# A change to a kernel

A Trainium2 kernel in Tile for eight cores. Each change is traced through the code before it is run; then its result is given, and at the end why.

## The inputs

From the reference program:

~~~python
kernel_name = 'mk_flamingo_gated_d1_seqx_r4_ed6da2'
~~~

The reference program's inputs, by name, type and shape, before any split over the cores:

~~~text
x: bfloat16 [8, 512, 512]
ctx_2048: bfloat16 [8, 1601, 512]
g_xattn: bfloat16 [1]
g_ffn: bfloat16 [1]
L0_xattn_wq: bfloat16 [512, 512]
L0_xattn_bq: bfloat16 [512]
L0_xattn_wkv: bfloat16 [1024, 512]
L0_xattn_bkv: bfloat16 [1024]
L0_xattn_wp: bfloat16 [512, 512]
L0_xattn_bp: bfloat16 [512]
L0_ffn_gate_w: bfloat16 [32, 512]
L0_ffn_gate_bias: bfloat16 [32]
L0_ffn_w1: bfloat16 [32, 512, 256]
L0_ffn_w2: bfloat16 [32, 256, 512]
L0_ffn_w3: bfloat16 [32, 512, 256]
L0_ffn_shared_gate: bfloat16 [512, 512]
L0_ffn_shared_up: bfloat16 [512, 512]
L0_ffn_shared_down: bfloat16 [512, 512]
~~~

## The kernel

This version passes the check below. Parts that the changes do not touch are left out, as marked.

~~~python
import numpy as np
import concourse.bass as bass
import concourse.tile as tile
from concourse import mybir
BF = mybir.dt.bfloat16
F16 = mybir.dt.float16
F32 = mybir.dt.float32
I32 = mybir.dt.int32
U32 = mybir.dt.uint32
ALU = mybir.AluOpType
ACTF = mybir.ActivationFunctionType
AX = mybir.AxisListType
PSUM = bass.MemoryType.PSUM
GROUPS = [list(range(8))]
MAGIC = 12582912.0
M = 1601
MT = 13
LAST = M - 12 * 128
NP = 6
LAG = 3
BG = 4
TW = 4
SHIFT = 10.0
ALLAX = ("core_a", "core_b", "hbm")
def input_shard_spec():
    return {
        "x": (ALLAX, None, None),
        "ctx_2048": (ALLAX, None, None),
        "L0_ffn_w1": (ALLAX, None, None),
        "L0_ffn_w2": (ALLAX, None, None),
        "L0_ffn_w3": (ALLAX, None, None),
    }
def mrows(i):
    return 128 if i < 12 else LAST
def kernel(tc, ins, outs):
    nc = tc.nc
    V, A, G, T, SY = nc.vector, nc.scalar, nc.gpsimd, nc.tensor, nc.sync
    out = outs[0]
    ms_cm = tc.manual_schedule(engines={mybir.EngineType.PE, mybir.EngineType.SP})
    ms_cm.__enter__()
    cst_cm = tc.tile_pool(name="cst", bufs=1)
    cst = cst_cm.__enter__()
    wk_cm = tc.tile_pool(name="wk", bufs=2)
    wk = wk_cm.__enter__()
    sm_cm = tc.tile_pool(name="sm", bufs=4)
    sm = sm_cm.__enter__()
    att_cm = tc.tile_pool(name="att", bufs=1)
    att = att_cm.__enter__()
    ap_cm = tc.tile_pool(name="ap", bufs=2, reuse_waits="tile")
    ap = ap_cm.__enter__()
    hd_cm = tc.tile_pool(name="hd", bufs=1)
    hd = hd_cm.__enter__()
    cin = ins["ctx_2048"][0, :, :]
    xs = cst.tile([128, 4, 512], BF, name="xs")
    xin = ins["x"].rearrange("b (t p) c -> p (b t) c", p=128)
    wq = hd.tile([128, 4, 512], BF, name="wq")
    wqin = ins["L0_xattn_wq"].rearrange("(t p) c -> p t c", p=128)
    wqT = att.tile([128, 4, 512], BF, name="wqT", tag="wqT")
    wq0 = att.tile([128, 4, 256], BF, name="wq0")
    wk0 = att.tile([128, 4, 256], BF, name="wk0")
    wkvT = att.tile([128, 4, 1024], BF, name="wkvT", tag="wkvT")
    ctxT = att.tile([128, 4, MT * 128], BF, name="ctxT", tag="ctxT")
    wkvin = ins["L0_xattn_wkv"]
    ctx = hd.tile([128, 4, 512], BF, name="ctx")
    wkv = hd.tile([128, 512], BF, name="wkv")
    SY.dma_start(out=xs[:, 0, :], in_=xin[:, 0, :])
    A.dma_start(out=wq[:, 0, :], in_=wqin[:, 0, :])
    SY.dma_start(out=wkv[:], in_=wkvin[0:128, :])
    SY.dma_start(out=ctx[:], in_=cin[0:512, :].rearrange("(t p) c -> p t c", p=128))
    SY.dma_start(out=xs[:, 1:4, :], in_=xin[:, 1:4, :])
    SY.dma_start(out=wq[:, 1:4, :], in_=wqin[:, 1:4, :])
    for k in range(4):
        SY.dma_start_transpose(out=wkvT[:, k, 128:1024], in_=wkvin[128:1024, k * 128:(k + 1) * 128])
    for k in range(4):
        SY.dma_start_transpose(out=ctxT[:, k, 512:1600], in_=cin[512:1600, k * 128:(k + 1) * 128])
    bqc = cst.tile([128, 4], BF, name="bqc")
    gg = cst.tile([128, 2], BF, name="gg")
    with nc.allow_non_contiguous_dma(reason="bias columns"):
        A.dma_start(out=bqc[:], in_=ins["L0_xattn_bq"][:].rearrange("(t p) -> p t", p=128))
    with nc.allow_non_contiguous_dma(reason="last row"):
        SY.dma_start(out=ctxT[:, :, 1600:1601], in_=cin[1600:1601, :].rearrange("o (k p) -> p k o", p=128))
    bvb = cst.tile([128, 512], BF, name="bvb")
    SY.dma_start(out=bvb[:], in_=ins["L0_xattn_bkv"][512:1024].unsqueeze(0).to_broadcast([128, 512]))
    SY.dma_start(out=gg[:, 0:1], in_=ins["g_xattn"][:].unsqueeze(0).to_broadcast([128, 1]))
    SY.dma_start(out=gg[:, 1:2], in_=ins["g_ffn"][:].unsqueeze(0).to_broadcast([128, 1]))
    bpb = cst.tile([128, 512], BF, name="bpb")
    SY.dma_start(out=bpb[:], in_=ins["L0_xattn_bp"][:].unsqueeze(0).to_broadcast([128, 512]))
    gbb = cst.tile([128, 32], BF, name="gbb")
    SY.dma_start(out=gbb[:], in_=ins["L0_ffn_gate_bias"][:].unsqueeze(0).to_broadcast([128, 32]))
    wp = hd.tile([128, 4, 512], BF, name="wp")
    SY.dma_start(out=wp[:], in_=ins["L0_xattn_wp"].rearrange("(t p) c -> p t c", p=128))
    gw = cst.tile([32, 512], BF, name="gw")
    SY.dma_start(out=gw[:], in_=ins["L0_ffn_gate_w"][:, :])
    nshift = cst.tile([128, 1], F32, name="nshift")
    V.memset(nshift[:], -SHIFT)
    warm = cst.tile([128, 1], F32, name="warm")
    A.activation(warm[:], nshift[:], ACTF.Exp)
    magic = cst.tile([128, 1], F32, name="magic")
    V.memset(magic[:], MAGIC)
    Di = cst.tile([128, 128], I32, name="Di")
    G.iota(Di[:], pattern=[[1, 128]], base=0, channel_multiplier=-1)
    mhalf = cst.tile([128, 1], F32, name="mhalf")
    G.memset(mhalf[:], -0.5)
    D = cst.tile([128, 128], BF, name="D")
    V.tensor_copy(D[:], Di[:])
    ident = cst.tile([128, 128], BF, name="ident")
    V.tensor_single_scalar(ident[:], D[:], 0.0, op=ALU.is_equal)
    ident32 = cst.tile([128, 128], F32, name="ident32")
    V.tensor_copy(ident32[:], ident[:])
    ones32 = cst.tile([128, 128], F32, name="ones32")
    G.memset(ones32[:], 1.0)
    tri = cst.tile([128, 128], BF, name="tri")
    ones = cst.tile([128, 128], BF, name="ones")
    it32i = cst.tile([128, 32], I32, name="it32i")
    G.iota(it32i[:], pattern=[[1, 32]], base=0, channel_multiplier=0)
    it32 = cst.tile([128, 32], F32, name="it32")
    pid = G.partition_id()
    rowi = cst.tile([128, 1], I32, name="rowi")
    G.iota(rowi[:], pattern=[[0, 1]], base=0, channel_multiplier=1)
    rowf = cst.tile([128, 1], F32, name="rowf")
    zt = cst.tile([128, 128], BF, name="zt")
    dup = cst.tile([128, 2, 2, 2, 32], F32, name="dup")
    for pp_ in range(2):
        V.tensor_copy(dup[:, pp_], ident32[:, 64 * pp_:64 * pp_ + 64].rearrange("x (a d) -> x a d", d=32).unsqueeze(2).to_broadcast([128, 2, 2, 32]))
    lowi = cst.tile([128, 1], I32, name="lowi")
    V.tensor_single_scalar(lowi[:], rowi[:], 32, op=ALU.bitwise_and)
    nlow = cst.tile([128, 1], F32, name="nlow")
    V.tensor_copy(nlow[:], lowi[:])
    V.tensor_single_scalar(nlow[:], nlow[:], -1.0 / 32.0, op=ALU.mult)
    sb2 = cst.tile([128, 8, 2], F32, name="sb2")
    ggf = cst.tile([128, 2], F32, name="ggf")
    tg = cst.tile([128, 2], F32, name="tg")
    tgfh = cst.tile([128, 1], F32, name="tgfh")
    hall = nc.dram_tensor("hall", [4, 8, 128, 512], BF)
    yall = nc.dram_tensor("yall", [4096 + 128, 512], BF)
    tabi = cst.tile([128, 8, 8], I32, name="tabi")
    G.iota(tabi[:], pattern=[[1, 8], [-1, 8]], base=0, channel_multiplier=0)
    tab = cst.tile([128, 8, 8], F32, name="tab")
    m8 = cst.tile([128, 8], F32, name="m8")
    rbi = cst.tile([128, 8, 4], I32, name="rbi")
    G.iota(rbi[:], pattern=[[128, 8], [1024, 4]], base=0, channel_multiplier=0)
    rbt = cst.tile([128, 32], F32, name="rbt")
    ohA = cst.tile([128, 4, 4, 32], F32, name="ohA")
    lpA = cst.tile([128, 4, 4], F32, name="lpA")
    wA = cst.tile([128, 4, 4], F32, name="wA")
    rbA = cst.tile([128, 4, 4], F32, name="rbA")
    flag = cst.tile([128, 1], I32, name="flag")
    nbad = cst.tile([128, 1], F32, name="nbad")
    rzA = cst.tile([128, 4, 4, 4], F32, name="rzA")
    srcf = cst.tile([128, 4], F32, name="srcf")
    it128 = cst.tile([128, 128], BF, name="it128")
    idacc = cst.tile([128, 64], BF, name="idacc")
    sgw = cst.tile([128, 32], F32, name="sgw")
    amq = cst.tile([128, 4, 4], F32, name="amq")
    pidf = cst.tile([128, 1], F32, name="pidf")
    def tg_prep():
        G.memset(ones[:], 1.0)
        G.memset(zt[:], 0.0)
        for k in range(4):
            SY.dma_start(out=yall[4096:4224, k * 128:(k + 1) * 128], in_=zt[:])
        G.tensor_single_scalar(tab[:], tabi[:], 0, op=ALU.is_gt)
        G.tensor_copy(m8[:], tab[:, bass.ds(pid, 1), :].rearrange("p o b -> p (o b)"))
        G.tensor_copy(rbt[:], rbi[:].rearrange("p a b -> p (a b)"))
        V.tensor_reduce(out=pidf[:], in_=m8[:], axis=AX.X, op=ALU.add)
        for t in range(4):
            G.tensor_single_scalar(srcf[:, t:t + 1], pidf[:], 8.0 * t, op=ALU.add)
        G.tensor_single_scalar(tri[:], D[:], 0.0, op=ALU.is_gt)
        G.tensor_copy(it32[:], it32i[:])
        G.tensor_copy(rowf[:], rowi[:])
        V.tensor_single_scalar(it128[:], D[:], rowf[:], op=ALU.add)
        G.tensor_copy(ggf[:], gg[:])
        A.activation(tg[:], ggf[:], ACTF.Tanh)
        G.tensor_single_scalar(tgfh[:], tg[:, 1:2], 0.5, op=ALU.mult)
    def run(*gens):
        gens = list(gens)
        while gens:
            for gn in list(gens):
                try:
                    next(gn)
                except StopIteration:
                    gens.remove(gn)
    def g_stats(src, tagp, res):
        st = sm.tile([128, 6], F32, name="st", tag="st" + tagp)
        V.bn_stats(st[:], src)
        yield
        mv = sm.tile([128, 2], F32, name="mv", tag="mv" + tagp)
        V.bn_aggr(mv[:], st[:])
        yield
        ve = sm.tile([128, 1], F32, name="ve", tag="ve" + tagp)
        V.tensor_single_scalar(ve[:], mv[:, 1:2], 1e-5, op=ALU.add)
        rstd = sm.tile([128, 1], F32, name="rstd", tag="rs" + tagp)
        G.tensor_tensor(out=rstd[:], in0=ve[:], in1=mhalf[:], op=ALU.pow)
        yield
        res["ln"] = (mv, rstd)
    def layer_stats(src, tagp):
        r = {}
        run(g_stats(src, tagp, r))
        return r["ln"]
    def round_clamp(src, inv, dst, eng):
        r1 = wk.tile([128, 512], F32, name="r1", tag="r1")
        if eng is A:
            A.activation(r1[:], src, ACTF.Identity, scale=inv, bias=magic[:])
        else:
            eng.tensor_scalar(out=r1[:], in0=src, scalar1=inv, scalar2=MAGIC, op0=ALU.mult, op1=ALU.add)
        for _ in range(1 if eng is V else 3):
            yield
        V.tensor_scalar(out=dst, in0=r1[:], scalar1=-MAGIC, scalar2=127.0, op0=ALU.add, op1=ALU.min)
        yield
    def diag_of(s):
        sdg = sm.tile([128, 128], F32, name="sdiag", tag="sdiag", bufs=4)
        V.tensor_single_scalar(sdg[:], ident32[:], s, op=ALU.mult)
        return sdg
    def g_quant(src, tagp, res):
        am = sm.tile([128, 1], F32, name="am", tag="am" + tagp)
        V.tensor_reduce(out=am[:], in_=src, axis=AX.X, op=ALU.max, apply_absolute_value=True)
        for _ in range(1):
            yield
        V.tensor_single_scalar(am[:], am[:], 127.0 * 1e-8, op=ALU.max)
        yield
        inv = sm.tile([128, 1], F32, name="inv", tag="inv" + tagp)
        V.reciprocal(inv[:], am[:])
        yield
        V.tensor_single_scalar(inv[:], inv[:], 127.0, op=ALU.mult)
        s = sm.tile([128, 1], F32, name="s", tag="s" + tagp)
        V.tensor_single_scalar(s[:], am[:], 1.0 / 127.0, op=ALU.mult)
        yield
        res["q"] = (s, inv)
    def quant_scale(src, tagp):
        r = {}
        run(g_quant(src, tagp, r))
        return r["q"]
    def weight_scale(wt, o0, o1, s, inv, tagp):
        n = o1 - o0
        am = sm.tile([128, n], F32, name="am", tag="wam" + tagp, bufs=1)
        for o in range(o0, o1):
            V.tensor_reduce(out=am[:, o - o0:o - o0 + 1], in_=wt[:, o, :], axis=AX.X, op=ALU.max, apply_absolute_value=True)
            yield
        sh = sm.tile([128, n], BF, name="wsh", tag="wsh" + tagp, bufs=1)
        lo = sm.tile([128, n], F32, name="wlo", tag="wlo" + tagp, bufs=1)
        r = sm.tile([128, n], F32, name="wr", tag="wr" + tagp, bufs=1)
        V.tensor_single_scalar(s, am[:], 1.0 / 127.0, op=ALU.mult)
        yield
        for it in range(2):
            V.tensor_copy(sh[:], s)
            yield
# ... lines 246 to 258 left out
        f = sm.tile([128, n], F32, name="wf", tag="wf" + tagp, bufs=1)
# ... lines 260 to 271 left out
    q2 = att.tile([128, 8, 512], F16, name="q2", tag="q2")
    KT2 = att.tile([128, 8, MT * 128], F16, name="KT2", tag="KT2")
    Va = att.tile([128, MT, 16, 33], F16, name="Va", tag="Va")
    xqT = att.tile([128, 4, 512], BF, name="xqT", tag="xqT")
    sxb = att.tile([128, 512], F32, name="sxb")
    wpT = cst.tile([128, 4, 512], BF, name="wpT")
    swp = cst.tile([128, 512], F32, name="swp")
    gwT = cst.tile([128, 4, 32], F32, name="gwT")
    swq = cst.tile([128, 4, 2], F32, name="swq")
    V.tensor_copy(swq[:, :, 1], bqc[:])
    invq = cst.tile([128, 4], F32, name="invq")
    swpc = cst.tile([128, 4], F32, name="swpc")
    invp = cst.tile([128, 4], F32, name="invp")
    osb = [None] * 4
    base = cst.tile([128, 4, 512], F32, name="base")
    selb = cst.tile([128, 4, 32], BF, name="selb")
    ps_cm = tc.tile_pool(name="ps", bufs=2, space=PSUM)
    ps = ps_cm.__enter__()
    pS_cm = tc.tile_pool(name="pS", bufs=2, space=PSUM)
    pS = pS_cm.__enter__()
    pA_cm = tc.tile_pool(name="pA", bufs=2, space=PSUM)
    pA = pA_cm.__enter__()
    def transpose4(src_fn, dst, rows=128, eng=None, clamp=False):
        pt = ps.tile([128, 4, 128], src_fn(0).dtype, name="pt", tag="m")
        for k in range(4):
            T.transpose(pt[:, k, :rows], src_fn(k), ident[:rows, :rows])
        if clamp:
            V.tensor_single_scalar(dst, pt[:, :, :rows], -127.0, op=ALU.max)
        elif eng is A:
            A.copy(dst, pt[:, :, :rows])
        else:
            V.tensor_copy(dst, pt[:, :, :rows])
    def bcast_row(sdg, dst, scalar=None):
        psx = ps.tile([128, 128], F32, name="psx", tag="m")
        T.matmul(psx[:], ones32[:], sdg[:], start=True, stop=True)
        if scalar is None:
            V.tensor_copy(dst, psx[:])
        else:
            V.tensor_single_scalar(dst, psx[:], scalar, op=ALU.mult)
    pre = {}
    def wq_pre(o0, o1, eng):
        yield from weight_scale(wq, o0, o1, swq[:, o0:o1, 0], invq[:, o0:o1], "q%d" % o0)
        for o in range(o0, o1):
            wqd = wk.tile([128, 512], BF, name="wqd", tag="wqd%d" % o, bufs=1)
            yield from round_clamp(wq[:, o, :], invq[:, o:o + 1], wqd[:], eng)
            pre["wq", o] = wqd
            yield
    def wq_prep(o):
# ... lines 320 to 322 left out
        pt = ps.tile([128, 4, 128], BF, name="pt", tag="m")
# ... lines 324 to 329 left out
        pd = ps.tile([128, 2, 2], F32, name="pd", tag="m")
# ... lines 331 to 333 left out
    def wp_pre():
        yield from weight_scale(wp, 0, 4, swpc[:], invp[:], "p")
        for o in range(4):
            wpd = wk.tile([128, 512], BF, name="wpd", tag="wpd%d" % o, bufs=1)
            yield from round_clamp(wp[:, o, :], invp[:, o:o + 1], wpd[:], G)
            pre["wp", o] = (wpd, diag_of(swpc[:, o:o + 1]))
            yield
    def wp_prep(o):
        bg_done("pwp")
        wpd, sdg = pre["wp", o]
        transpose4(lambda k: wpd[:, k * 128:(k + 1) * 128], wpT[:, :, o * 128:(o + 1) * 128], clamp=True)
        bcast_row(sdg, swp[:, o * 128:(o + 1) * 128], tg[:, 0:1])
    def x_pre(t, eng):
        r = {}
        yield from g_stats(xs[:, t, :], "x", r)
        mv, rstd = r["ln"]
        xn = wk.tile([128, 512], F32, name="xn", tag="xn")
        V.tensor_scalar(out=xn[:], in0=xs[:, t, :], scalar1=mv[:, 0:1], scalar2=rstd[:], op0=ALU.subtract, op1=ALU.mult)
        yield
        yield from g_quant(xn[:], "x", r)
        s, inv = r["q"]
        xq = wk.tile([128, 512], BF, name="xq", tag="xq", bufs=4)
        yield from round_clamp(xn[:], inv[:], xq[:], eng)
        pre["x", t] = (diag_of(s[:]), xq)
    def x_prep(t):
        if t:
            bg_done("px%d" % t)
        sdg, xq = pre["x", t]
        transpose4(lambda k: xq[:, k * 128:(k + 1) * 128], xqT[:, :, t * 128:(t + 1) * 128], clamp=True)
        bcast_row(sdg, sxb[:, t * 128:(t + 1) * 128])
    def dup_cols(dst, src):
        dv = dst.rearrange("p k (h r d) -> p k h r d", r=2, d=32)
        for r in range(2):
            V.tensor_copy(dv[:, :, :, r, :], src.rearrange("p k (h d) -> p k h d", d=32))
    def q_dup(pr, t0, t1):
        n = (t1 - t0) * 128
        pq = ps.tile([128, 512], F32, name="pq", tag="m")
        for k in range(4):
            T.matmul(pq[:, :n], wq0[:, k, pr * 128:(pr + 1) * 128], xqT[:, k, t0 * 128:t1 * 128], start=(k == 0), stop=(k == 3))
        qf = wk.tile([128, 512], F32, name="qf", tag="qf", bufs=1)
        V.scalar_tensor_tensor(out=qf[:, :n], in0=pq[:, :n], scalar=sb2[:, pr, 0:1], in1=sxb[:, t0 * 128:t1 * 128], op0=ALU.mult, op1=ALU.mult)
        qh = wk.tile([128, 512], F16, name="qh", tag="qh")
        V.tensor_single_scalar(qh[:, :n], qf[:, :n], sb2[:, pr, 1:2], op=ALU.add)
        V.scalar_tensor_tensor(out=qf[:, :n], in0=qh[:, :n], scalar=nlow[:], in1=qf[:, :n], op0=ALU.mult, op1=ALU.add)
        V.tensor_single_scalar(q2[:, pr, t0 * 128:t1 * 128], qf[:, :n], sb2[:, pr, 1:2], op=ALU.add)
    def q_proj(g, t0, t1):
        n = (t1 - t0) * 128
        pq = ps.tile([128, 512], F32, name="pq", tag="m")
        for k in range(4):
            T.matmul(pq[:, :n], wqT[:, k, g * 128:(g + 1) * 128], xqT[:, k, t0 * 128:t1 * 128], start=(k == 0), stop=(k == 3))
        qf = wk.tile([128, 512], F32, name="qf", tag="qf", bufs=1)
        V.scalar_tensor_tensor(out=qf[:, :n], in0=pq[:, :n], scalar=swq[:, g, 0:1], in1=sxb[:, t0 * 128:t1 * 128], op0=ALU.mult, op1=ALU.mult)
        qh = wk.tile([128, 2, 512], F16, name="qh", tag="qh2")
        V.tensor_single_scalar(qh[:, 0, :n], qf[:, :n], swq[:, g, 1:2], op=ALU.add)
        V.scalar_tensor_tensor(out=qh[:, 1, :n], in0=qf[:, :n], scalar=swq[:, g, 1:2], in1=qh[:, 0, :n], op0=ALU.add, op1=ALU.subtract)
        for h in range(4):
            for r in range(2):
                p0 = 64 * (h % 2) + 32 * r
                SY.dma_start(out=q2[p0:p0 + 32, 2 * g + h // 2, t0 * 128:t1 * 128], in_=qh[32 * h:32 * h + 32, r, :n])
    def k_dup(pr, c, eng=None):
        n = 512 if c < 3 else LAST
        pk = ps.tile([128, 512], F32, name="pk", tag="m")
        for k in range(4):
            T.matmul(pk[:, :n], wk0[:, k, pr * 128:(pr + 1) * 128], ctxT[:, k, c * 512:c * 512 + n], start=(k == 0), stop=(k == 3))
        (A.copy if eng is A else V.tensor_copy)(KT2[:, pr, c * 512:c * 512 + n], pk[:, :n])
    ktg = {}
    def k_proj(g, c):
        n = 512 if c < 3 else LAST
        if c == 0:
            ktg[g] = att.tile([128, MT * 128], F16, name="KTg", tag="KTg", bufs=1)
        pk = ps.tile([128, 512], F32, name="pk", tag="m")
# ... lines 405 to 407 left out
        if c == 3:
            for h in range(4):
                for r in range(2):
                    p0 = 64 * (h % 2) + 32 * r
                    SY.dma_start(out=KT2[p0:p0 + 32, 2 * g + h // 2, 0:M], in_=ktg[g][32 * h:32 * h + 32, 0:M])
    def v_proj(g, c):
        mts = list(range(c * 4, min(c * 4 + 4, MT)))
        r = 128 if c < 3 else LAST
        pv = ps.tile([128, 4, 128], F32, name="pv", tag="m")
        for j, i in enumerate(mts):
            for k in range(4):
                T.matmul(pv[:r, j, :], ctxT[:, k, i * 128:i * 128 + r], wkvT[:, k, 512 + g * 128:512 + (g + 1) * 128], start=(k == 0), stop=(k == 3))
        n = len(mts)
        (A.copy if g == 0 else V.tensor_copy)(Va[:r, c * 4:c * 4 + n, g * 4:g * 4 + 4, 0:32], pv[:r, 0:n, :].rearrange("p j (h d) -> p j h d", d=32))
    SCALE = 1.0 / float(np.sqrt(32.0))
    side = []
    done = set()
    def add(tag, fn, *args):
        side.append((tag, fn, args))
    def pop():
        if side:
            tag, fn, args = side.pop(0)
            fn(*args)
            done.add(tag)
    def need(*tags):
        for tag in tags:
            while tag not in done:
                assert side, tag
                pop()
    def base_prep():
        tbp = wk.tile([128, 512], F32, name="tbp", tag="xn")
        V.tensor_single_scalar(tbp[:], bpb[:], tg[:, 0:1], op=ALU.mult)
        for t in range(4):
            V.tensor_tensor(out=base[:, t, :], in0=xs[:, t, :], in1=tbp[:], op=ALU.add)
    mw = {}
    def gw_prep():
        transpose4(lambda k: gw[:, k * 128:(k + 1) * 128], gwT[:], rows=32)
        pw = ps.tile([128, 32], F32, name="pw", tag="m")
        for k in range(4):
            T.matmul(pw[:], ones32[:], gwT[:, k, :], start=(k == 0), stop=(k == 3))
        V.tensor_copy(sgw[:], pw[:])
    def expert_tiles():
        mw["w"] = (att.tile([128, 4, 4, 256], BF, name="w1", tag="wkvT"), mw["pool"].tile([128, 4, 2, 512], BF, name="w2", tag="w2"),
                   att.tile([128, 4, 4, 256], BF, name="w3", tag="ctxT"))
        w1, w2, w3 = mw["w"]
        for e in range(4):
            SY.dma_start(out=w1[:, e], in_=ins["L0_ffn_w1"][e].rearrange("(k p) f -> p k f", p=128))
            SY.dma_start(out=w3[:, e], in_=ins["L0_ffn_w3"][e].rearrange("(k p) f -> p k f", p=128))
            SY.dma_start(out=w2[:, e], in_=ins["L0_ffn_w2"][e].rearrange("(k p) f -> p k f", p=128))
    def expert_weights():
        hd_cm.__exit__(None, None, None)
        mw["cm"] = tc.tile_pool(name="mw", bufs=1)
        mw["pool"] = mw["cm"].__enter__()
        expert_tiles()
        sh["sd"] = mw["pool"].tile([128, 4, 512], BF, name="sd")
        SY.dma_start(out=sh["sd"][:], in_=ins["L0_ffn_shared_down"].rearrange("(t p) c -> p t c", p=128))
    def ffn_weights():
        sh["sg"] = att.tile([128, 4, 512], BF, name="sg", tag="xqT")
        sh["su"] = att.tile([128, 4, 512], BF, name="su", tag="wqT")
        for n in ("sg", "su"):
            SY.dma_start(out=sh[n][:], in_=ins["L0_ffn_shared_" + {"sg": "gate", "su": "up"}[n]].rearrange("(t p) c -> p t c", p=128))
    sh = {}
    def run_(fn, *a):
        run(fn(*a))
    pt = ps.tile([128, 4, 128], BF, name="pt", tag="m")
# ... lines 473 to 488 left out
    def bg(tag, gn):
        bgs.append([tag, gn])
# ... lines 491 to 503 left out
    def bg_done(tag):
        while tag not in done:
            assert bgs, tag
            bg_step(1)
    def chain(*items):
        for tag, gn in items:
            yield from gn
            done.add(tag)
    bg("A", chain(("px1", x_pre(1, G)), ("px3", x_pre(3, G))))
# ... lines 513 to 540 left out
    def qtag(g, qt):
        if g == 0:
            return "q01" if qt else None
        return "q%d0" % g
    units = []
# ... lines 546 to 552 left out
    def unit_S(u):
# ... lines 554 to 556 left out
        if g or c:
            need("kd%d" % g if g else "k0%d" % c)
        mts = list(range(c * 4, min(c * 4 + 4, MT)))
        r = 128 if c < 3 else LAST
        S = pS.tile([128, 2, 512], F32, name="S", tag="S")
        for j, mi in enumerate(mts):
# ... lines 563 to 566 left out
    def unit_exp(u):
        g, qt, c, pair = u
        n = (min(c * 4 + 4, MT) - c * 4) * 128
        r = 128 if c < 3 else LAST
        S = live[u]
        P = ap.tile([128, 2, 512], F16, name="P", tag="P", bufs=NP)
        A.activation(P[:r, :, :n], S[:r, :, :n], ACTF.Exp, scale=SCALE, bias=nshift[:r, :])
        live[u] = P
    def unit_AV(u):
        g, qt, c, pair = u
        need("v%d%d" % (g, c))
        mts = list(range(c * 4, min(c * 4 + 4, MT)))
        r = 128 if c < 3 else LAST
        if c == 0 and pair == 0:
            avs[(g, qt)] = pA.tile([128, 4, 33], F32, name="av", tag="av")
        av = avs[(g, qt)]
        P = live.pop(u)
# ... lines 584 to 588 left out
        if c == 3 and pair == 1:
            if osb[qt] is None:
                osb[qt] = ap.tile([128, 512], F32, name="osb", tag="osb%d" % qt, bufs=1)
# ... lines 592 to 598 left out
    def tail(t):
        z = zs.setdefault(t, {})
        yield from g_quant(amq[:, t, :], "o", z)
        s, inv = z["q"]
        z["s"] = s
        oq = ap.tile([128, 512], BF, name="oq", tag="oq", bufs=1)
        yield from round_clamp(osb[t][:], inv[:], oq[:], V)
        z["oq"] = oq
        for _ in range(TW):
            yield
        oq = z["oq"]
        z["oqT"] = ap.tile([128, 4, 128], BF, name="oqT", tag="oqT", bufs=1)
        transpose4(lambda k: oq[:, k * 128:(k + 1) * 128], z["oqT"][:], clamp=True)
        yield
        for _ in range(TW):
            yield
        po = ps.tile([128, 512], F32, name="po", tag="m")
        for k in range(4):
            T.matmul(po[:], z["oqT"][:, k, :], wpT[:, k, :], start=(k == 0), stop=(k == 3))
        xt = wk.tile([128, 512], F32, name="xt", tag="xn")
# ... lines 619 to 624 left out
        for _ in range(TW - 2):
            yield
        ph = ps.tile([128, 4, 128], F32, name="ph", tag="m")
        for k in range(4):
            T.transpose(ph[:, k, :], x1[:, k * 128:(k + 1) * 128], ident32[:])
        hT32 = ap.tile([128, 4, 128], F32, name="hT32", tag="hT32", bufs=1)
        st = sm.tile([128, 6], F32, name="st", tag="sth")
# ... lines 632 to 635 left out
        mv = sm.tile([128, 2], F32, name="mv", tag="mvh")
        V.bn_aggr(mv[:], st[:])
        yield
        ve = sm.tile([128, 1], F32, name="ve", tag="veh")
        V.tensor_single_scalar(ve[:], mv[:, 1:2], 1e-5, op=ALU.add)
        rstd = sm.tile([128, 1], F32, name="rstd", tag="rsh")
        G.tensor_tensor(out=rstd[:], in0=ve[:], in1=mhalf[:], op=ALU.pow)
        nm = sm.tile([128, 1], F32, name="nmh", tag="nmh")
        V.tensor_single_scalar(nm[:], mv[:, 0:1], -1.0, op=ALU.mult)
        for _ in range(TW - 1):
            yield
        pg = ps.tile([128, 32], F32, name="pg", tag="m")
        for k in range(4):
            T.matmul(pg[:], hT32[:, k, :], gwT[:, k, :], start=(k == 0), stop=(k == 3))
        hr = sm.tile([128, 1], F32, name="hr", tag="hrh")
        V.tensor_single_scalar(hr[:], rstd[:], 0.5, op=ALU.mult)
        yield
        sc = sm.tile([128, 32], F32, name="sc", tag="sc")
# ... lines 654 to 656 left out
        hb = z.get("hb") or ap.tile([128, 512], BF, name="hb", tag="hb%d" % t, bufs=1)
# ... lines 658 to 664 left out
        scb = sm.tile([128, 32], F32, name="scb", tag="scb")
        V.tensor_tensor(out=scb[:], in0=sc[:], in1=gbb[:], op=ALU.add)
        yield
        srt = sm.tile([128, 4, 8], F32, name="srt", tag="srt")
        for gi in range(4):
            V.max(out=srt[:, gi, :], in_=scb[:, gi * 8:(gi + 1) * 8])
        gs = sm.tile([128, 8], F32, name="gs", tag="gs")
# ... lines 672 to 675 left out
        gsr = sm.tile([128, 8], F32, name="gsr", tag="gsr")
        V.max(out=gsr[:], in_=gs[:])
        yield
        gix = sm.tile([128, 8], U32, name="gix", tag="gix")
        V.max_index(out=gix[:], in_max=gsr[:], in_values=gs[:])
        yield
        gixf = sm.tile([128, 2], F32, name="gixf", tag="gixf")
        V.tensor_copy(gixf[:], gix[:, 0:2])
        yield
        gm = sm.tile([128, 2, 4], F32, name="gm", tag="gm")
        V.tensor_tensor(out=gm[:], in0=it32[:, 0:4].unsqueeze(1).to_broadcast([128, 2, 4]), in1=gixf[:].unsqueeze(2).to_broadcast([128, 2, 4]), op=ALU.is_equal)
        yield
        gmask = sm.tile([128, 4], F32, name="gmask", tag="gmask")
        V.tensor_tensor(out=gmask[:], in0=gm[:, 0, :], in1=gm[:, 1, :], op=ALU.add)
        yield
        tmp = sm.tile([128, 32], F32, name="tmp", tag="tmp")
        V.tensor_tensor(out=tmp[:].rearrange("p (g e) -> p g e", e=8), in0=scb[:].rearrange("p (g e) -> p g e", e=8), in1=gmask[:].unsqueeze(2).to_broadcast([128, 4, 8]), op=ALU.mult)
        yield
        tv = sm.tile([128, 8], F32, name="tv", tag="tv")
        V.max(out=tv[:], in_=tmp[:])
        yield
        tix = sm.tile([128, 8], U32, name="tix", tag="tix")
        V.max_index(out=tix[:], in_max=tv[:], in_values=tmp[:])
        yield
        tixf = sm.tile([128, 4], F32, name="tixf", tag="tixf")
# ... lines 701 to 707 left out
        rk = sm.tile([128, 4, 32, 2], BF, name="rk", tag="rk", bufs=1)
# ... lines 709 to 712 left out
        for _ in range(TW):
            yield
        oh, sc = z["oh"], z["sc"]
        pp = ps.tile([128, 32], F32, name="pp", tag="m")
        for u in range(t + 1):
            T.matmul(pp[:], tri[:] if u == t else ones[:], selb[:, u, :], start=(u == 0), stop=(u == t))
        pk = sm.tile([128, 4, 32], F32, name="pk2", tag="pk2", bufs=1)
        V.tensor_tensor(out=pk[:], in0=oh, in1=pp[:].unsqueeze(1).to_broadcast([128, 4, 32]), op=ALU.mult)
# ... lines 721 to 724 left out
        OHp = ap.tile([128, 4, 128], BF, name="OHp", tag="h32", bufs=1)
        V.tensor_tensor(out=OHp[:], in0=it128[:].unsqueeze(1).to_broadcast([128, 4, 128]), in1=lp.unsqueeze(2).to_broadcast([128, 4, 128]), op=ALU.is_equal)
        yield
        pi = ps.tile([128, 64], F32, name="pi", tag="m")
        for k in range(4):
            T.matmul(pi[:], OHp[:, k, :], rk[:, k].rearrange("p e c -> p (e c)"), start=(k == 0), stop=(k == 3))
        if t == 0:
            V.tensor_copy(idacc[:], pi[:])
        else:
            V.tensor_tensor(out=idacc[:], in0=pi[:], in1=idacc[:], op=ALU.add)
        yield
        hT = z.get("hT") or ap.tile([128, 4, 128], BF, name="hT", tag="hT%d" % t, bufs=1)
# ... lines 737 to 739 left out
        ww = sm.tile([128, 4, 32], F32, name="ww", tag="ww", bufs=1)
# ... lines 741 to 745 left out
        wsum = sm.tile([128, 1], F32, name="wsum", tag="wsum")
# ... lines 747 to 756 left out
        rbk = sm.tile([128, 4, 32], F32, name="rbk", tag="ww", bufs=1)
# ... lines 758 to 761 left out
    def safe_attention():
        idh = ap.tile([128, 128], F16, name="idh", tag="P", bufs=NP)
        V.tensor_copy(idh[:], ident[:])
        for qt in range(4):
            osb[qt] = ap.tile([128, 512], F32, name="osb", tag="osb%d" % qt, bufs=1)
            for h in range(16):
                p0, pr, g = 64 * (h % 2), h // 2, h // 4
                qh = q2[p0:p0 + 64, pr, qt * 128:(qt + 1) * 128]
                mx = sm.tile([128, 4], F32, name="mx", tag="mx")
                for c in range(4):
                    n = 512 if c < 3 else LAST
                    S = pM.tile([128, 512], F32, name="S1", tag="s", bufs=2)
                    T.matmul(S[:, :n], qh, KT2[p0:p0 + 64, pr, c * 512:c * 512 + n], start=True, stop=True)
                    V.tensor_reduce(out=mx[:, c:c + 1], in_=S[:, :n], axis=AX.X, op=ALU.max)
                nm = sm.tile([128, 1], F32, name="nm", tag="nm")
                V.tensor_reduce(out=nm[:], in_=mx[:], axis=AX.X, op=ALU.max)
                V.tensor_single_scalar(nm[:], nm[:], -SCALE, op=ALU.mult)
                av = pM.tile([128, 33], F32, name="av1", tag="pob")
                for c in range(4):
                    n = 512 if c < 3 else LAST
                    S = pM.tile([128, 512], F32, name="S2", tag="s", bufs=2)
                    T.matmul(S[:, :n], qh, KT2[p0:p0 + 64, pr, c * 512:c * 512 + n], start=True, stop=True)
                    P = ap.tile([128, 512], F16, name="P1", tag="P", bufs=NP)
                    A.activation(P[:, :n], S[:, :n], ACTF.Exp, scale=SCALE, bias=nm[:])
                    pt = ps.tile([128, 4, 128], F16, name="pt1", tag="m")
                    mts = list(range(c * 4, min(c * 4 + 4, MT)))
                    r = 128 if c < 3 else LAST
                    for j, mi in enumerate(mts):
                        T.transpose(pt[:r, j, :], P[:, j * 128:j * 128 + r], idh[:])
                    PT = ap.tile([128, 4, 128], F16, name="PT", tag="P", bufs=NP)
                    V.tensor_copy(PT[:r, :len(mts), :], pt[:r, :len(mts), :])
                    for j, mi in enumerate(mts):
                        T.matmul(av[:], PT[:r, j, :], Va[:r, mi, h, :], start=(mi == 0), stop=(mi == MT - 1))
                rs = sm.tile([128, 1], F32, name="rsz", tag="rsz")
# ... lines 796 to 799 left out
    def check_rows():
        okf = sm.tile([128, 64], F32, name="okf", tag="okf", bufs=1)
        rv = rzA[:].rearrange("p a b c -> p (a b c)")
        V.tensor_single_scalar(okf[:], rv, 1e-9, op=ALU.is_ge)
        V.scalar_tensor_tensor(out=okf[:], in0=rv, scalar=2000.0, in1=okf[:], op0=ALU.is_le, op1=ALU.mult)
        okm = sm.tile([128, 1], F32, name="okm", tag="okm", bufs=1)
        V.tensor_reduce(out=okm[:], in_=okf[:], axis=AX.X, op=ALU.min)
        V.tensor_scalar(out=okm[:], in0=okm[:], scalar1=-1.0, scalar2=1.0, op0=ALU.mult, op1=ALU.add)
        pf = pM.tile([128, 1], F32, name="pf", tag="c")
        T.matmul(pf[:], ones32[:], okm[:], start=True, stop=True)
        V.tensor_copy(nbad[:], pf[:])
    def shared(t):
        z = zs[t]
        p1 = pM.tile([128, 4, 128], F32, name="p1", tag="s", bufs=2)
# ... lines 814 to 816 left out
        p2 = pM.tile([128, 4, 128], F32, name="p2", tag="s", bufs=2)
# ... lines 818 to 820 left out
        th = wk.tile([128, 4, 128], F32, name="th", tag="qh2")
# ... lines 822 to 825 left out
        gt = ap.tile([128, 4, 128], BF, name="gt", tag="gt")
        V.tensor_tensor(out=gt[:], in0=p2[:], in1=th[:], op=ALU.mult)
        yield
        p3 = pM.tile([128, 512], F32, name="p3", tag="s", bufs=2)
# ... lines 830 to 833 left out
    NU = len(units)
    def after_AV(u):
        g, qt, c, pair = u
        if (g, c, pair) == (3, 3, 1) and qt < 3:
            need("mw")
            bg("tail%d" % qt, tail(qt))
# ... lines 840 to 861 left out
    pM_cm = tc.tile_pool(name="pM", bufs=1, space=PSUM)
    pM = pM_cm.__enter__()
    kept = {}
    def keep(name, shape, dt):
        if name not in kept:
            kept[name] = cst.tile(shape, dt, name=name)
        return kept[name]
    def seq(*gens):
        for gn in gens:
            yield from gn
    def finish(redo):
        if redo:
# ... lines 874 to 877 left out
                run(tail(t))
            ffn_weights()
            expert_tiles()
        w1, w2, w3 = mw["w"]
        filler = seq(*[shared(t) for t in range(4)])
        def fill(n=1):
            for _ in range(n):
                next(filler, None)
        cnt = keep("cnt", [128, 33], F32)
        own = keep("own", [128, 8, 4], F32)
        call = keep("call", [128, 8, 33], F32)
        idv = keep("idv", [128, 8, 4, 2], BF)
        with tc.collective(replica_groups=GROUPS, shared_outs=[hall[t] for t in range(4)] + [own[:], call[:], idv[:]], sems=7) as cc:
            for t in range(3):
                cc.remote_dma_broadcast_einops(hall[t], zs[t]["hb"][:], remote_sem=cc.sems[t], repeat="R p f -> S R p f")
            for i, _ in enumerate(tail(3)):
                if i == 6 and not redo:
                    check_rows()
            pc = pM.tile([128, 32], F32, name="pc", tag="c")
            for u in range(4):
                T.matmul(pc[:], ones[:], selb[:, u, :], start=(u == 0), stop=(u == 3))
            V.tensor_copy(cnt[:, 0:32], pc[:])
            V.tensor_copy(cnt[:, 32:33], nbad[:])
            cc.remote_dma_broadcast_einops(own[:], cnt[:, 0:32].rearrange("p (a b) -> p a b", b=4), remote_sem=cc.sems[4], rearrange="R p S f -> S p R f")
            cc.remote_dma_broadcast_einops(idv[:].rearrange("p s i c -> p s (i c)"), idacc[:].rearrange("p (s f) -> p s f", s=8), remote_sem=cc.sems[5], rearrange="R p S f -> S p R f")
            cc.remote_dma_broadcast_einops(call[:], cnt[:], remote_sem=cc.sems[6], repeat="R p f -> S p R f")
            cc.remote_dma_broadcast_einops(hall[3], zs[3]["hb"][:], remote_sem=cc.sems[3], repeat="R p f -> S R p f")
            for t in range(3):
                cc.wait_inc(cc.sems[t], 16, acquire=[hall[t]])
            cc.wait_inc(cc.sems[4], 16, acquire=[own[:]])
            cc.wait_inc(cc.sems[5], 16, acquire=[idv[:]])
            cc.wait_inc(cc.sems[3], 16, acquire=[hall[3]])
            cc.wait_inc(cc.sems[6], 16, acquire=[call[:]])
        ms2 = tc.manual_schedule(engines={mybir.EngineType.PE, mybir.EngineType.SP, mybir.EngineType.Pool, mybir.EngineType.DVE})
        ms2.__enter__()
        fill(3)
        sums = [keep("sum%d" % j, [128, 12, 4], F32) for j in range(3)]
        for j in range(3):
            V.memset(sums[j][:, 0:4, :], 0.0)
        for j in range(3):
            sh_ = 1 << j
            src = sums[j - 1] if j else None
            if j == 0:
                V.tensor_copy(sums[0][:, 4:5, :], own[:, 0:1, :])
                V.tensor_tensor(out=sums[0][:, 5:12, :], in0=own[:, 1:8, :], in1=own[:, 0:7, :], op=ALU.add)
            else:
                V.tensor_tensor(out=sums[j][:, 4:12, :], in0=src[:, 4:12, :], in1=src[:, 4 - sh_:12 - sh_, :], op=ALU.add)
        bs = sums[2][:, 3:11, :]
        pm = pM.tile([128, 4, 2], F32, name="pm", tag="c")
        obs = [ap.tile([128, 512], BF, name="ob%d" % i, tag="osb%d" % i, bufs=1) for i in range(4)]
        hflat = hall[:, :, :, :].rearrange("t b p f -> (t b p) f")
        Xa = att.tile([128, 3, 512], BF, name="Xa", tag="KTg")
        Xb = att.tile([128, 512], BF, name="Xb", tag="sxb")
        X = [Xa[:, 0, :], Xa[:, 1, :], Xa[:, 2, :], Xb[:, :]]
        S8 = [None] * 4
        for i in range(5):
            if i < 4:
                S8[i] = ap.tile([128, 8, 128], BF, name="S8", tag="P", bufs=NP)
                V.tensor_tensor(out=S8[i][:], in0=D[:].unsqueeze(1).to_broadcast([128, 8, 128]), in1=bs[:, :, i:i + 1].to_broadcast([128, 8, 128]), op=ALU.is_equal)
                for b in range(8):
                    T.matmul(pm[:, i, :], S8[i][:, b, :], idv[:, b, i, :], start=(b == 0), stop=(b == 7), skip_group_check=True)
            if i == 1:
                fill(1)
            if i:
                mt = sm.tile([128, 2], F32, name="mt", tag="mt")
                V.tensor_copy(mt[:], pm[:, i - 1, :])
                tki = sm.tile([128, 1], I32, name="tki", tag="tki")
                V.scalar_tensor_tensor(out=tki[:], in0=mt[:, 0:1], scalar=128.0, in1=mt[:, 1:2], op0=ALU.mult, op1=ALU.add)
                G.indirect_dma_start(out=X[i - 1], out_offset=None, in_=hflat, in_offset=bass.IndirectOffsetOnAxis(ap=tki[:, 0:1], axis=0),
                                     bounds_check=4095, oob_is_err=False)
        def expert(i):
            xe = ap.tile([128, 4, 128], BF, name="xe", tag="P", bufs=NP)
            transpose4(lambda k: X[i][:, k * 128:(k + 1) * 128], xe[:])
            yield
            ph = pM.tile([128, 4, 128], F32, name="ph", tag="ph", bufs=2)
            for f in range(2):
                for k in range(4):
                    T.matmul(ph[:, f, :], w1[:, i, k, f * 128:(f + 1) * 128], xe[:, k, :], start=(k == 0), stop=(k == 3))
            for f in range(2):
                for k in range(4):
                    T.matmul(ph[:, 2 + f, :], w3[:, i, k, f * 128:(f + 1) * 128], xe[:, k, :], start=(k == 0), stop=(k == 3))
            eth = ap.tile([128, 2, 128], F32, name="eth", tag="P", bufs=NP)
            A.activation(eth[:], ph[:, 0:2, :], ACTF.Tanh, scale=0.5)
            esl = ap.tile([128, 2, 128], F32, name="esl", tag="P", bufs=NP)
            V.scalar_tensor_tensor(out=esl[:], in0=eth[:], scalar=1.0, in1=ph[:, 0:2, :], op0=ALU.add, op1=ALU.mult)
            eg = ap.tile([128, 2, 128], BF, name="eg", tag=["oq", "oqT"][i % 2], bufs=1)
            V.scalar_tensor_tensor(out=eg[:], in0=esl[:], scalar=0.5, in1=ph[:, 2:4, :], op0=ALU.mult, op1=ALU.mult)
            yield
            pob = pM.tile([128, 512], F32, name="pob", tag="pob")
            for f in range(2):
                T.matmul(pob[:], eg[:, f, :], w2[:, i, f, :], start=(f == 0), stop=(f == 1))
            A.copy(obs[i][:], pob[:])
            yield
        ex = [expert(i) for i in range(4)]
        yv = yall[0:4096, :].rearrange("(i s p) f -> i s p f", i=4, s=8)
        with tc.collective(replica_groups=GROUPS, shared_outs=[yv[i] for i in range(4)], sems=4) as cc:
            for n, i in enumerate((0, 0, 1, 1, 0, 2, 2, 1, 3, 3, 2, 3)):
                next(ex[i])
                if n in (4, 7, 10, 11):
                    cc.remote_dma_broadcast_einops(yv[i], obs[i][:], remote_sem=cc.sems[i], repeat="R p f -> S R p f")
            for i in range(4):
                cc.wait_inc(cc.sems[i], 16, acquire=[yv[i]])
        Bo = keep("Bo", [128, 32], F32)
        cm8 = ap.tile([128, 8, 32], F32, name="cm8", tag="h32", bufs=1)
        V.tensor_tensor(out=cm8[:], in0=call[:, :, 0:32], in1=m8[:].unsqueeze(2).to_broadcast([128, 8, 32]), op=ALU.mult)
        V.tensor_reduce(out=Bo[:], in_=cm8[:].rearrange("p b e -> p e b"), axis=AX.X, op=ALU.add)
        pB = ap.tile([128, 16, 32], F32, name="pB", tag="hT32", bufs=1)
        V.tensor_tensor(out=pB[:], in0=ohA[:].rearrange("p t k e -> p (t k) e"), in1=Bo[:].unsqueeze(1).to_broadcast([128, 16, 32]), op=ALU.mult)
        pos = keep("pos", [128, 16], F32)
        V.tensor_reduce(out=pos[:], in_=pB[:], axis=AX.X, op=ALU.add)
        V.tensor_tensor(out=pos[:], in0=pos[:], in1=lpA[:].rearrange("p t k -> p (t k)"), op=ALU.add)
        drop = keep("drop", [128, 16], F32)
        V.tensor_scalar(out=drop[:], in0=pos[:], scalar1=127.5, scalar2=4096.0, op0=ALU.is_gt, op1=ALU.mult)
        V.scalar_tensor_tensor(out=pos[:], in0=pos[:], scalar=127.0, in1=rbA[:].rearrange("p t k -> p (t k)"), op0=ALU.min, op1=ALU.add)
        yix = keep("yix", [128, 16], I32)
        V.tensor_tensor(out=yix[:], in0=drop[:], in1=pos[:], op=ALU.max)
        fin = [ap.tile([128, 512], BF, name="fin%d" % t, tag="hT%d" % t, bufs=1) for t in range(4)]
        gat = {}
        def gather(t):
            for k in range(4):
                if k % 2 == 0:
                    gat[t, k // 2] = ap.tile([128, 2, 512], BF, name="gat", tag="P", bufs=NP)
                G.indirect_dma_start(out=gat[t, k // 2][:, k % 2, :], out_offset=None, in_=yall[:, :], in_offset=bass.IndirectOffsetOnAxis(ap=yix[:, 4 * t + k:4 * t + k + 1], axis=0),
                                     bounds_check=4223, oob_is_err=False)
        def combine(t):
            for k in range(4):
                V.scalar_tensor_tensor(out=base[:, t, :] if k < 3 else fin[t][:], in0=gat[t, k // 2][:, k % 2, :], scalar=wA[:, t, k:k + 1], in1=base[:, t, :], op0=ALU.mult, op1=ALU.add)
        ov = out.rearrange("r (t p) h -> t p r h", p=128)
        fall = [att.tile([128, 8, 512], BF, name="fall0", tag="ctxT"), att.tile([128, 8, 512], BF, name="fall1", tag="wkvT"), mw["pool"].tile([128, 8, 512], BF, name="fall2", tag="w2"),
                att.tile([128, 8, 256], BF, name="fall3", tag="xqT"), att.tile([128, 8, 256], BF, name="fall4", tag="wqT")]
        gather(0)
        gather(1)
        fill(8)
        with tc.collective(replica_groups=GROUPS, shared_outs=[f[:] for f in fall], sems=5) as cc:
            for t in range(4):
                combine(t)
                if t == 0:
                    fill(4)
                for j, src in ([(t, fin[t][:])] if t < 3 else [(3, fin[3][:, 0:256]), (4, fin[3][:, 256:512])]):
                    cc.remote_dma_broadcast_einops(fall[j][:], src, remote_sem=cc.sems[j], repeat="R p f -> S p R f")
                if t < 2:
                    gather(t + 2)
            for j in range(5):
                cc.wait_inc(cc.sems[j], 16, acquire=[fall[j][:]])
        for t in range(3):
            SY.dma_start(out=ov[t], in_=fall[t][:])
        for j in range(2):
            SY.dma_start(out=ov[3][:, :, j * 256:(j + 1) * 256], in_=fall[3 + j][:])
        ms2.__exit__(None, None, None)
    finish(False)
    sm_f = sm.tile([128, 1], F32, name="smf", tag="smf", bufs=1)
    V.tensor_reduce(out=sm_f[:], in_=kept["call"][:, :, 32], axis=AX.X, op=ALU.add)
    V.tensor_copy(flag[:], sm_f[:])
    rbad = nc.values_load(flag[0:1, 0:1], min_val=0, max_val=1024)
    with tc.If(rbad > 0):
        finish(True)
    ms_cm.__exit__(None, None, None)
    for cm in (pM_cm, ps_cm, mw["cm"], ap_cm, att_cm, sm_cm, wk_cm, cst_cm):
        cm.__exit__(None, None, None)
~~~

## The check

Each version is built for the chip and then run in the instruction-level simulator with its race detector on. The run must end, and the outputs must be finite and agree with the reference within bounds. A version can fail by a data race, a semaphore race, a deadlock, NaN or inf, wrong values, a read of memory that it has not written, or a refusal by the build. The simulator fills memory that was never written with NaN and refuses most reads of bytes that still belong to an earlier tile. Tile gives a tile its slot at its first write; tiles of one tag take their slots in the order in which the code first writes them, while other ready work may be reordered; a deadlock over slots is found when the kernel is built.

## Change 1, to the kernel above

~~~diff
--- before.py
+++ after.py
@@ -2,6 +2,7 @@
 import concourse.bass as bass
 import concourse.tile as tile
 from concourse import mybir
+from concourse.replica_groups import get_cc_xor_peer_info
 BF = mybir.dt.bfloat16
 F16 = mybir.dt.float16
 F32 = mybir.dt.float32
@@ -115,6 +116,7 @@
     G.iota(it32i[:], pattern=[[1, 32]], base=0, channel_multiplier=0)
     it32 = cst.tile([128, 32], F32, name="it32")
     pid = G.partition_id()
+    spid = SY.partition_id()
     rowi = cst.tile([128, 1], I32, name="rowi")
     G.iota(rowi[:], pattern=[[0, 1]], base=0, channel_multiplier=1)
     rowf = cst.tile([128, 1], F32, name="rowf")
@@ -1002,27 +1004,34 @@
         def combine(t):
             for k in range(4):
                 V.scalar_tensor_tensor(out=base[:, t, :] if k < 3 else fin[t][:], in0=gat[t, k // 2][:, k % 2, :], scalar=wA[:, t, k:k + 1], in1=base[:, t, :], op0=ALU.mult, op1=ALU.add)
+        def to_rank0(cc, sem, parts):
+            for arm in tc.SwitchCoreId([mybir.EngineType.Pool]):
+                me = arm.logical % 8
+                peer = get_cc_xor_peer_info(arm.logical, me, node_id_4=arm.node_id_4)
+                for dst, src in parts:
+                    cc.remote_dma(dst[:, me, :], src, remote_sem=sem, pid=peer.peer_pid, routing_id=peer.peer_routing_id, dma_engine_mask=peer.peer_dma_mask)
+                if me == 0:
+                    n = sum(bin(get_cc_xor_peer_info(arm.logical + r, r, node_id_4=arm.node_id_4).peer_dma_mask).count("1") for r in range(8))
+                    cc.wait_inc(sem, n * len(parts), acquire=[dst[:] for dst, _ in parts])
         ov = out.rearrange("r (t p) h -> t p r h", p=128)
         fall = [att.tile([128, 8, 512], BF, name="fall0", tag="ctxT"), att.tile([128, 8, 512], BF, name="fall1", tag="wkvT"), mw["pool"].tile([128, 8, 512], BF, name="fall2", tag="w2"),
                 att.tile([128, 8, 256], BF, name="fall3", tag="xqT"), att.tile([128, 8, 256], BF, name="fall4", tag="wqT")]
         gather(0)
         gather(1)
         fill(8)
-        with tc.collective(replica_groups=GROUPS, shared_outs=[f[:] for f in fall], sems=5) as cc:
+        with tc.collective(replica_groups=GROUPS, shared_outs=[f[:] for f in fall], sems=4) as cc:
             for t in range(4):
                 combine(t)
                 if t == 0:
                     fill(4)
-                for j, src in ([(t, fin[t][:])] if t < 3 else [(3, fin[3][:, 0:256]), (4, fin[3][:, 256:512])]):
-                    cc.remote_dma_broadcast_einops(fall[j][:], src, remote_sem=cc.sems[j], repeat="R p f -> S p R f")
+                to_rank0(cc, cc.sems[t], [(fall[t], fin[t][:])] if t < 3 else [(fall[3], fin[3][:, 0:256]), (fall[4], fin[3][:, 256:512])])
                 if t < 2:
                     gather(t + 2)
-            for j in range(5):
-                cc.wait_inc(cc.sems[j], 16, acquire=[fall[j][:]])
-        for t in range(3):
-            SY.dma_start(out=ov[t], in_=fall[t][:])
-        for j in range(2):
-            SY.dma_start(out=ov[3][:, :, j * 256:(j + 1) * 256], in_=fall[3 + j][:])
+        with tc.If(spid == 0):
+            for t in range(3):
+                SY.dma_start(out=ov[t], in_=fall[t][:])
+            for j in range(2):
+                SY.dma_start(out=ov[3][:, :, j * 256:(j + 1) * 256], in_=fall[3 + j][:])
         ms2.__exit__(None, None, None)
     finish(False)
     sm_f = sm.tile([128, 1], F32, name="smf", tag="smf", bufs=1)
~~~

### Trace

1. The diff, hunk by hunk.
- Import: adds `get_cc_xor_peer_info`. No buffers.
- Setup: `spid = SY.partition_id()`, a core number held by SP beside `pid` on GpSimd.
- New `to_rank0(cc, sem, parts)`: per-core arms on Pool, one `remote_dma` per part into `dst[:, me, :]`, and a `wait_inc` in the arm with `me == 0`.
- Last collective: `sems=5` becomes `sems=4`. Five broadcasts become four `to_rank0` calls (tiles `fall0`..`fall4`, tags ctxT, wkvT, w2, xqT, wqT). The five closing waits of 16 go.
- The output stores of `fall` go under `tc.If(spid == 0)`.

2. Addressing of the sends. `me = arm.logical % 8`, and the peer comes from `get_cc_xor_peer_info(arm.logical, me, ...)`.
- For logical 0, `me` = 0 and 0 xor 0 = 0, a send to itself. For logical 3, 3 xor 3 = 0. For logical 7, 7 xor 7 = 0. For logical 13, `me` = 5 and 13 xor 5 = 8, the first core of its group.
- By the name of the helper, every arm aims at rank 0. Its body is not printed.
- Destination slices are `fall0[:, 0, :]` through `fall0[:, 7, :]`, eight disjoint [128, 512] slices of a [128, 8, 512] tile. No two senders share bytes.

3. Shapes and layout against the old form. `repeat="R p f -> S p R f"` put sender R at index R of dimension 1 on each receiver S; `dst[:, me, :]` puts sender `me` at the same index.
- `fin[t][:]` is [128, 512] BF for t < 3. For t = 3 the two halves are [128, 256] and go to `fall[3]` and `fall[4]`, each [128, 8, 256].
- Dim 0 is the partition and the inner dimension is contiguous, so the Trainium skill's rule that a DMA takes the partition from dim 0 alone is kept. The stores to `ov` read the same indices as before.

4. Semaphore counts. Does the wait in rank 0's arm match what arrives?
- `n` sums the set bits of the masks for `arm.logical + r` with xor `r`, r = 0..7, evaluated with `arm.logical` the group's first core. Those are the sender-side masks that the eight sends pass as `dma_engine_mask`.
- The passing broadcast waits for 16 per tile: eight senders, two increments each. The new count is derived from the masks in use, so it need not equal 16; with two bits per mask it is 16.
- For t = 3, two parts share `cc.sems[3]`. The wait is `n * 2`, that is 32 with two bits each. A wait at the full total cannot pass with one part missing, whichever part lands first. The Trainium skill warns that two DMAs sharing a semaphore make intermediate values meaningless; here only the total is awaited, and both `fall[3]` and `fall[4]` are acquired at it.
- Semaphores 0..2 have one part each. Four are requested and indices 0..3 are used.

5. The waits now stand between sends. Can rank 0 hang?
- Rank 0, t = 0: `combine(0)` on VectorE, `fill(4)`, the send to itself, then the wait for all eight senders, and only then `gather(2)` on Pool.
- Ranks 1..7 have no `wait_inc` in their arms. Their tile 0 needs `gather(0)`, issued before the collective, and `combine(0)`. Nothing there waits for a later Pool instruction of rank 0.
- At t = 1 the same holds before `gather(3)`. At t = 2 and 3 there is no later gather.
- The read of `yall` in `gather` depends on the earlier collective, already completed by `cc.wait_inc(cc.sems[i], 16, acquire=[yv[i]])`. No cycle.

6. Slots of tag P in the gathers. `gather(0)` and `gather(1)` take four of NP = 6 slots. `gather(2)` takes two more, and `gather(3)` needs the slots that `combine(0)` has finished with. `combine(0)` comes earlier in the VectorE program and needs no Pool work after `gather(0)`. The new Pool wait only delays `gather(2)` and `gather(3)`. Closed.

7. Removed waits on ranks 1..7. Who still needs them there?
- The only readers of `fall` were the output stores. On ranks other than 0 these are skipped by `spid == 0`, and no data lands in their `fall`.
- On rank 0 the arm's acquire of `fall[t]` comes before the SP reads in program order, and Tile orders a reader after the acquiring access. No unordered read shows.
- Sources: `fin[t]` sits in tag `hT%d`, and `fin` is not rewritten in this pass. The redo could rewrite it, after a load of `flag`. `remote_dma` is given only `remote_sem`, as the broadcasts were; the source's release belongs to the collective's own tracking, which is not printed.

8. Entry to the collective. Could a fast rank write rank 0's `fall0` while rank 0 still reads w3 from the ctxT slot? `shared_outs=[f[:] for f in fall]` is unchanged and names all five tiles, so the peers' ready signal for those tiles still stands before any send. The four other tags are covered by the same list. This closes the overlap with the old weights.

9. `tc.If(spid == 0)`. The body holds only SP DMAs, and the condition is a value that SP read itself. `bass.ds(pid, 1)` already uses the same kind of value on GpSimd. The existing If, `rbad > 0`, uses a value from `nc.values_load`; here an equality on one engine's value is used. Whether the builder takes that form is not printed, so it remains a risk and not a finding. Likewise `tc.SwitchCoreId([mybir.EngineType.Pool])` lists the engine of all its contents, since the remote DMAs and waits are Pool work under the collective.

10. The output on ranks 1..7. Formerly every core stored all of `ov`, the full [8, 512, 512] result. Now only rank 0 does. Do the unwritten copies count?
- `out` is indexed `r (t p) h` with all eight ranks in it, so a single copy carries the whole answer and the other seven were duplicates.
- If the check read each core's copy, the seven would hold memory never written, that is NaN. If it reads one copy, rank 0's is complete: eight senders times four tiles all stored.
- The check text speaks of "the outputs" and does not say which copy is read. This is the largest doubt, and no printed line fails on it.

11. The redo. `finish(True)` runs on all ranks or none, since `call[:, :, 32]` gathers the same eight counts everywhere. Rank 0 stores `out` again after its first stores on the same DRAM tensor, tracked by Tile. No asymmetric entry arises.

12. Weighing. Addressing, counts, slots, entry and ordering close on the printed lines. The doubts left are the unwritten copies on ranks 1..7 (NaN if they are compared) and, behind that, a refusal of the new Switch or If form. The riskiest new access is rank 0's read of `fall[3]` and `fall[4]` after a shared semaphore; it is closed by `cc.wait_inc(sem, n * len(parts), acquire=[dst[:] for dst, _ in parts])`. The forecast is a pass, with moderate confidence.

Verdict before the run: it passes the check (chance of passing: 60 in 100).

### Result

The version passed the check.

## Why change 1 passed

A near version read memory that it had not written, or went out of bounds:

~~~text
concourse.bass_interp.WorkerFailure: Worker process crashed during simulation: 2 (exit code 1), 3 (exit code 1), 4 (exit code 1), 5 (exit code 1), 6 (exit code 1), 7 (exit code 1), 8 (exit code 1)
Worker 2 raised RuntimeError: Attempt to read data for sbuf tensor fall0_4098 (id: 507) accessed memory that's potentially conflicting with
- w3_1909 (line 452, id: 228)
(The other workers' errors are in this exception's `raised`, and on stderr.)
~~~

From that version to this one:

~~~diff
--- before.py
+++ after.py
@@ -117,4 +117,5 @@
     it32 = cst.tile([128, 32], F32, name="it32")
     pid = G.partition_id()
+    spid = SY.partition_id()
     rowi = cst.tile([128, 1], I32, name="rowi")
     G.iota(rowi[:], pattern=[[0, 1]], base=0, channel_multiplier=1)
@@ -1027,8 +1028,9 @@
                 if t < 2:
                     gather(t + 2)
-        for t in range(3):
-            SY.dma_start(out=ov[t], in_=fall[t][:])
-        for j in range(2):
-            SY.dma_start(out=ov[3][:, :, j * 256:(j + 1) * 256], in_=fall[3 + j][:])
+        with tc.If(spid == 0):
+            for t in range(3):
+                SY.dma_start(out=ov[t], in_=fall[t][:])
+            for j in range(2):
+                SY.dma_start(out=ov[3][:, :, j * 256:(j + 1) * 256], in_=fall[3 + j][:])
         ms2.__exit__(None, None, None)
     finish(False)
~~~

The riskiest point is the read of `fall` after the collective. Every send goes to `dst[:, me, :]` on rank 0, and the only acquire, `cc.wait_inc(sem, n * len(parts), acquire=[dst[:] for dst, _ in parts])`, stands under `if me == 0:`. On the seven other cores nothing writes `fall`.

The near version stored `fall` on every core. Its workers 2 to 8 crashed, and worker 2's message says the read of `fall0` met bytes of `w3`, the earlier tile of tag `ctxT`. Worker 1 is not in the list; likely it is rank 0, the one core whose `fall` was filled. The messages of the others are not printed.

`with tc.If(spid == 0):` now keeps the stores to the core that received the data, and `spid = SY.partition_id()` gives SP, which issues them, the core number. The rule comes from the check and the message: most reads of bytes that still belong to an earlier tile are refused, and the read of `fall0` was.

On rank 0 the acquire makes those later reads wait for the count. `wait_inc` itself holds no engine, so `gather(2)` and `gather(3)` are not delayed. The pass shows that the outputs compared do not need the other cores' stores.

On a chip. No chip run of this version is shown, and a pass in the simulator leaves that open.

The trace in hindsight. The forecast was right. Step 7 decided it: `fall` is read only by the stores, which ranks other than 0 skip, and rank 0 reads after the acquire. Step 5 is false in "the send to itself, then the wait for all eight senders, and only then": `cc.wait_inc` by default executes nothing and holds no engine. Step 6 is false in "the new Pool wait only delays `gather(2)` and `gather(3)`": it delays neither. Step 5's "At t = 1 the same holds before `gather(3)`" falls with its first sentence, and step 9 is false where it counts `wait_inc` itself as work that Pool executes. The result settles step 9's doubt over `tc.If(spid == 0)` and `SwitchCoreId`, and step 10's over the unwritten copies. Steps 2 and 4 rested partly on a helper whose body is not printed, and the end of step 7 on unprinted tracking of the source.

To carry over. When a broadcast to all cores becomes a send to one and the other cores do not write the destination tile themselves, check that every later read of it is confined to the core that receives and acquires it; elsewhere the slot still holds an earlier tile's bytes, as `w3`'s here, or memory that was never written.
